# A change to a kernel

A Trainium2 kernel in raw Bass. Each change is traced through the code before it is run; then its result is given, and at the end why.

## The inputs

From the reference program:

~~~python
kernel_name = 'mk_adaln_d2_jaxref_r4_f5cc38'
~~~

The reference program's inputs, by name, type and shape:

~~~text
L0_attn_x: float32 [2, 2048, 256]
L0_attn_ln0_w: float32 [256]
L0_attn_ln0_b: float32 [256]
L0_attn_ln1_w: float32 [256]
L0_attn_ln1_b: float32 [256]
L0_attn_ln2_w: float32 [256]
L0_attn_ln2_b: float32 [256]
L0_attn_time_decay: float32 [256]
L0_attn_time_first: float32 [256]
L0_attn_tmk: float32 [256]
L0_attn_tmv: float32 [256]
L0_attn_tmr: float32 [256]
L0_attn_Wk: float32 [256, 256]
L0_attn_Wv: float32 [256, 256]
L0_attn_Wr: float32 [256, 256]
L0_attn_Wo: float32 [256, 256]
L0_attn_cmk: float32 [256]
L0_attn_cmr: float32 [256]
L0_attn_Wfk: float32 [1024, 256]
L0_attn_Wfr: float32 [256, 256]
L0_attn_Wfv: float32 [256, 1024]
L0_ffn_w1: float32 [1024, 256]
L0_ffn_b1: float32 [1024]
L0_ffn_w2: float32 [256, 1024]
L0_ffn_b2: float32 [256]
L0_c: float32 [2, 256]
L0_wmod: float32 [256, 1536]
L1_attn_wq: float32 [256, 256]
L1_attn_bq: float32 [256]
L1_attn_wk: float32 [256, 256]
L1_attn_bk: float32 [256]
L1_attn_wv: float32 [256, 256]
L1_attn_bv: float32 [256]
L1_attn_wo: float32 [256, 256]
L1_attn_bo: float32 [256]
L1_ffn_gamma_light: float32 [256]
L1_ffn_wq_light: float32 [256, 512]
L1_ffn_wkv_light: float32 [256, 1024]
L1_ffn_wo_light: float32 [512, 256]
L1_ffn_q_routing_token: float32 [256]
L1_ffn_kv_routing_token: float32 [256]
L1_ffn_gamma_heavy: float32 [256]
L1_ffn_wq_heavy: float32 [256, 512]
L1_ffn_wkv_heavy: float32 [1024, 256]
L1_ffn_wo_heavy: float32 [512, 256]
L1_c: float32 [2, 256]
L1_wmod: float32 [256, 1536]
~~~

## The kernel

This version passes the check below. Parts that the changes do not touch are left out, as marked.

~~~python
import math
from contextlib import ExitStack
import numpy as np
import concourse.bass as bass
from concourse import mybir
F32 = mybir.dt.float32
BF16 = mybir.dt.bfloat16
I32 = mybir.dt.int32
ALU = mybir.AluOpType
ACT = mybir.ActivationFunctionType
AX = mybir.AxisListType
P = 128
# ... lines 13 to 17 left out
TT = T // P
CH = 512
CT = CH // P
NC = T // CH
H = 1024
KH = H // P
# ... lines 24 to 29 left out
class Room:
# ... lines 31 to 40 left out
    def sb(self, name, shape, dt=F32):
        return self.stack.enter_context(self.nc.sbuf_tensor(f"{self.name}_{name}", shape, dt))
    def ps(self, name, shape, dt=F32):
        return self.stack.enter_context(self.nc.psum_tensor(f"{self.name}_{name}", shape, dt))
# ... lines 45 to 47 left out
class Early(Room):
# ... lines 49 to 51 left out
    def __enter__(self):
        Room.__enter__(self)
        self.at = {n: self.sb(n, shape) for n, (shape, _) in self.sources.items()}
# ... lines 55 to 57 left out
        for n, (_, source) in self.sources.items():
# ... lines 59 to 61 left out
def blocks(w):
# ... lines 63 to 70 left out
def sweep(eng, step):
    step(None, (0, 0), None)
    step((0, 0), (0, 1), None)
    with eng.Fori(0, NC - 1) as i:
        step((i, 1), (i + 1, 0), (i, 0))
        step((i + 1, 0), (i + 1, 1), (i, 1))
    step((NC - 1, 1), None, (NC - 1, 0))
    step(None, None, (NC - 1, 1))
def flat(ap):
    return ap.rearrange("p a b -> p (a b)")
def row4(row, n=CT):
    return row.unsqueeze(1).broadcast_to([row.shape[0], n, row.shape[1]])
class Norm:
# ... lines 84 to 89 left out
    def stats(self, dve, chain, s, src, src_ready=None):
        for j in range(CT):
            last = dve.bn_stats(self.st[:, s, j], src[:, j])
# ... lines 93 to 115 left out
    def scaled(self, dve, chain, s, out, src, scale, shift):
        for j in range(CT):
            last = dve.scalar_tensor_tensor(out(j), src(j), self.mv[:, s, j, 0:1], scale, ALU.subtract, ALU.mult)
# ... lines 119 to 129 left out
    def apply(self, dve, chain, s, out, src):
# ... lines 131 to 133 left out
        for j in range(CT):
            last = dve.tensor_scalar(out[:, j], src[:, j], self.mv[:, s, j, 0:1], self.rs[:, s, j:j + 1],
                                     ALU.subtract, ALU.mult)
        return last
def transposes(pe, out, src, ident):
    for h in range(KD):
        for j in range(CT):
            last = pe.transpose(out[:, h, j * P:(j + 1) * P], src[:, j, h * P:(h + 1) * P], ident)
    return last
def phase_norms(kit, S, soon):
# ... lines 144 to 146 left out
    with Room(nc, "nrm") as r:
# ... lines 148 to 152 left out
        pT = r.ps("pT", [P, B, KD, CH])
# ... lines 154 to 160 left out
        pR = r.ps("pR", [P, 3, 512])
        pC = r.ps("pC", [P, 32])
# ... lines 163 to 167 left out
        n3_free, n3_ready, turned, h_ready = r.sem("n3_free"), r.sem("n3_ready"), r.sem("turned"), r.sem("h_ready")
        norm = Norm(r)
        x_d = ins["x"].rearrange("(s c j p) d -> s c p j d", s=B, c=NC, p=P)
        with nc.Block() as block:
            @block.sync
            def _(sp):
                for l in range(2):
                    sp.dma_start(cT[:, l], blocks(ins[f"cT{l}"])).then_inc(c_in, 16)
                sp.dma_start(wmod[:, 0], blocks(ins["L0_wmod"])).then_inc(w_in[0], 16)
                sp.dma_start(ident[:], ins["ident"]).then_inc(loads, 16)
                for n, name in enumerate(("ln0_w", "ln0_b")):
                    sp.dma_start(ln0[:, n], ins[name].partition_broadcast(P)).then_inc(loads, 16)
                sp.dma_start(lncol[:], ins["lncol"]).then_inc(loads, 16)
                for s in range(B):
                    sp.wait_ge(x_used, 1)
                    sp.sem_inc(x_used, -1)
                    sp.dma_start(xin[:, s], x_d[s, 0]).then_inc(x_in[s], 16)
                sp.dma_start(wmod[:, 1], blocks(ins["L1_wmod"])).then_inc(w_in[1], 16)
                with sp.Fori(1, NC) as i:
                    for s in range(B):
                        sp.wait_ge(x_used, 1)
                        sp.sem_inc(x_used, -1)
                        sp.dma_start(xin[:, s], x_d[s, bass.ds(i, 1)].rearrange("a p j d -> p (a j) d")).then_inc(x_in[s], 16)
                for e in soon:
                    e.issue(sp)
            @block.gpsimd
            def _(pool):
                pool.memset(hT[:, :, :, 0:1], 0.0).then_inc(zeroed, 1)
# ... lines 196 to 235 left out
            def _(pe):
# ... lines 237 to 258 left out
                with pe.Fori(0, NC) as i:
                    for s in range(B):
# ... lines 261 to 264 left out
                        transposes(pe, pT[:, s], n3[:, s], ident[:]).then_inc(turned, 1)
            @block.scalar
            def _(act):
# ... lines 268 to 283 left out
                for n in range(2 * KD * B):
                    act.activation(rep[:, n], ones[:], ACT.Copy,
# ... lines 286 to 290 left out
                def second_layer():
# ... lines 292 to 295 left out
                    act.activation(cols[:, :, 0], pc[:, :, 0], ACT.Copy)
                    act.activation(cols[:, :, 1], pc[:, :, 1], ACT.Identity, bias=ones[:, 0:1])
                def chunk(i, beside=None):
# ... lines 299 to 303 left out
                    for s in range(B):
                        act.wait_ge(turned, 1)
                        act.sem_inc(turned, -1)
# ... lines 307 to 315 left out
def phase_wkv(kit, S, early):
    nc, ins = kit.nc, kit.ins
    hT, yT = S["hT"], S["hT"]
    with Room(nc, "wkv") as r:
# ... lines 320 to 331 left out
        ps = r.ps("ps", [P, 3, KD, CH])
        consts, mixed = r.sem("consts"), r.sem("mixed")
# ... lines 334 to 338 left out
        with nc.Block() as block:
            @block.scalar
            def _(act):
                early.wait(act)
                act.activation(uw[:, 1], uw[:, 1], ACT.Exp).then_inc(consts, 1)
                act.wait_ge(consts, 5)
                def step(now, following, before):
# ... lines 346 to 360 left out
                    if following:
# ... lines 362 to 364 left out
                        for n in range(2):
                            act.wait_ge(proj_done, 1)
                            act.sem_inc(proj_done, -1)
                            for h in range(KD):
                                last = act.activation(kv[:, s, n, h], ps[:, n, h], ACT.Copy)
# ... lines 370 to 372 left out
                        for h in range(KD):
                            last = act.activation(sr[:, s, h], ps[:, 2, h], ACT.Sigmoid)
                        last.then_inc(ps_free, 1)
                        act.drain().then_inc(kv_ready, 1)
                sweep(act, step)
            @block.tensor
            def _(pe):
                pe.wait_ge(mixed, 1)
                def step(now, following, before):
                    if following:
                        i, s = following
                        for n in range(3):
                            pe.wait_ge(ps_free, 1)
                            pe.sem_inc(ps_free, -1)
                            for o in range(KD):
                                for k in range(KD):
                                    for shift in range(2):
                                        mm = pe.matmul(ps[:, n, o], W[shift][n][:, k, o * P:(o + 1) * P],
                                                       hT[:, k, s, bass.ds(i * CH + 1 - shift, CH)],
                                                       start=(k == shift == 0), stop=(k == KD - 1 and shift == 1))
                            mm.then_inc(proj_done, 1)
                sweep(pe, step)
            @block.vector
            def _(dve):
                dve.wait_ge(consts, 1)
                dve.tensor_scalar(uw[:, 1], uw[:, 1], -1.0, None, ALU.mult).then_inc(consts, 1)
                dve.tensor_scalar(omt[:], tm[:], -1.0, 1.0, ALU.mult, ALU.add).then_inc(consts, 1)
                dve.memset(pp[:, :, :, 0:1], -1e38)
                dve.memset(aa[:, :, :, 0:1], 0.0)
                dve.memset(bb[:, :, :, 0:1], 0.0).then_inc(consts, 1)
                dve.sem_inc(y_ready, 2)
                dve.sem_inc(ps_free, 3)
                dve.wait_ge(consts, 4)
                dve.sem_inc(consts, 1)
# ... lines 407 to 465 left out
                sweep(dve, step)
def phase_channel_mix(kit, S, early, soon):
    nc, ins = kit.nc, kit.ins
    x0, hT, rows, ident = S["x0"], S["hT"], S["rows"], S["ident"]
    with Room(nc, "cmx") as r:
# ... lines 471 to 481 left out
        pA = r.ps("pA", [P, CT, D])
        pT = r.ps("pT", [P, KD, CH])
        pF = r.ps("pF", [P, 2, CH])
        pO = r.ps("pO", [P, 2, 512])
        consts, x_in, x_free = r.sem("consts"), [r.sem("x_in0"), r.sem("x_in1")], r.sem("x_free")
        y_ready, wo_done, pA_free = r.sem("y_ready"), r.sem("wo_done"), r.sem("pA_free")
        n_ready, turned, t_free = r.sem("n_ready"), r.sem("turned"), r.sem("t_free")
# ... lines 489 to 494 left out
        with nc.Block() as block:
            @block.sync
            def _(sp):
                soon.issue(sp)
                with sp.Fori(0, NC) as i:
                    for s in range(B):
                        sp.wait_ge(x_free, 1)
                        sp.sem_inc(x_free, -1)
                        sp.dma_start(xin[:, s], x_d[s, bass.ds(i, 1)].rearrange("a p j d -> p (a j) d")).then_inc(x_in[s], 16)
            @block.scalar
            def _(act):
                early.wait(act)
                act.wait_ge(consts, 1)
                c = Chain(act, a_steps)
                def step(now, following, before):
                    if following:
                        i, s = following
                        for h in range(KD):
                            last = act.activation(yc[:, s, h], hT[:, h, s, bass.ds(i * CH, CH)], ACT.Copy)
# ... lines 514 to 526 left out
                    if following:
                        s = following[1]
                        act.wait_ge(turned, 1)
                        act.sem_inc(turned, -1)
                        c.link(act.activation(h2T[:, s, :, 0:1], h2T[:, s, :, CH:CH + 1], ACT.Copy))
# ... lines 532 to 535 left out
                        for n in range(2):
                            for h in range(KD):
                                last = act.activation(xm[:, s, n, h], h2T[:, s, h, 0:CH], ACT.Copy, scale=omc[:, n, h:h + 1])
# ... lines 539 to 541 left out
                sweep(act, step)
            @block.tensor
            def _(pe):
                early.wait(pe)
                pe.sem_inc(x_free, 2)
                def step(now, following, before):
# ... lines 548 to 578 left out
                    if following:
# ... lines 580 to 584 left out
                        transposes(pe, pT, n2[:, s], ident[:]).then_inc(turned, 1)
# ... lines 586 to 602 left out
                sweep(pe, step)
            @block.vector
            def _(dve):
# ... lines 606 to 608 left out
                dve.memset(norm.eps[:], EPS).then_inc(consts, 1)
# ... lines 610 to 663 left out
                sweep(dve, step)
def binarized(kit, r, S, early, w1T, w2T):
    nc, ins, ident = kit.nc, kit.ins, S["ident"]
    with Room(nc, "bin") as q:
        w = [early.at["w1"], early.at["w2"]]
        sgn = [q.sb(f"s{n}", [P, H // P * D]) for n in range(2)]
        al = [q.sb("al0", [P, KH]), q.sb("al1", [P, KD])]
        ps = q.ps("ps", [P, 4, 4, P])
# ... lines 672 to 678 stand in the diff
            @block.scalar
            def _(act):
# ... lines 681 to 686 stand in the diff
                dve.wait_ge(signed, 2)
                c = Chain(dve, steps)
                for n in range(2):
                    k, m = shape[n]
                    c.link(dve.tensor_reduce(al[n][:], view(w, n), AX.X, ALU.add, apply_absolute_value=True))
                    c.link(dve.tensor_scalar(al[n][:], al[n][:], 1.0 / m, None, ALU.mult))
                    for j in range(k):
                        last = dve.scalar_tensor_tensor(view(sgn, n)[:, j], view(sgn, n)[:, j], al[n][:, j:j + 1],
# ... lines 695 to 711 stand in the diff
                        if g >= 4:
                            pe.wait_ge(freed, g - 3)
                    mm = pe.transpose(ps[:, g % 4, i % 4], view(w, n)[:, k, a * P:(a + 1) * P], ident[:])
                    if i % 4 == 3:
                        mm.then_inc(turned, 1)
def phase_ffn(kit, S, early, soon):
    nc, ins = kit.nc, kit.ins
    x, rows, cols, ident = S["x0"], S["rows"], S["cols"], S["ident"]
    with Room(nc, "ffn") as r:
        w1T = r.sb("w1T", [P, KD, H])
        w2T = r.sb("w2T", [P, KH, D])
        binarized(kit, r, S, early, w1T, w2T)
# ... lines 724 to 730 left out
        pT = r.ps("pT", [P, KD, CH])
        pF = r.ps("pF", [P, 4, CH])
        pO = r.ps("pO", [P, 2, 512])
        loads, consts = r.sem("loads"), r.sem("consts")
        n_ready, turned, t_free, f_ready = r.sem("n_ready"), r.sem("turned"), r.sem("t_free"), r.sem("f_ready")
        w1_done, pF_free, g_ready = r.sem("w1_done"), r.sem("pF_free"), r.sem("g_ready")
        w2_done, o_free, steps = r.sem("w2_done"), r.sem("o_free"), r.sem("steps")
        with nc.Block() as block:
            @block.sync
            def _(sp):
                sp.dma_start(b1[:], ins["b1col"]).then_inc(loads, 16)
                sp.dma_start(b2[:], ins["b2"].partition_broadcast(P)).then_inc(loads, 16)
                soon.issue(sp)
            @block.scalar
            def _(act):
                act.wait_ge(loads, 32)
                act.wait_ge(consts, 1)
                def step(now, following, before):
                    if following:
                        norm.root(act, following[1])
                    if now:
                        s = now[1]
                        for m in range(KH):
                            act.wait_ge(w1_done, 1)
                            act.sem_inc(w1_done, -1)
                            act.activation(g[:, s, m], pF[:, m % 4], ACT.Gelu, bias=b1[:, m:m + 1]).then_inc(pF_free, 1)
                        act.drain().then_inc(g_ready, 1)
                    if following:
                        s = following[1]
                        act.wait_ge(turned, 1)
                        act.sem_inc(turned, -1)
                        for h in range(KD):
                            last = act.activation(fT[:, s, h], pT[:, h], ACT.Identity,
                                                  scale=cols[:, 0, 1, h, s:s + 1], bias=cols[:, 0, 0, h, s:s + 1])
                        last.then_inc(f_ready, 1)
                sweep(act, step)
            @block.tensor
            def _(pe):
                pe.sem_inc(pF_free, 4)
                def step(now, following, before):
                    if now:
# ... lines 772 to 774 left out
                        for m in range(KH):
                            pe.wait_ge(pF_free, 1)
                            pe.sem_inc(pF_free, -1)
                            for k in range(KD):
                                mm = pe.matmul(pF[:, m % 4], w1T[:, k, m * P:(m + 1) * P], fT[:, s, k],
                                               start=(k == 0), stop=(k == KD - 1))
                            mm.then_inc(w1_done, 1)
                    if following:
                        pe.wait_ge(n_ready, 1)
                        pe.sem_inc(n_ready, -1)
                        transposes(pe, pT, n1[:, following[1]], ident[:]).then_inc(turned, 1)
                    if before:
# ... lines 787 to 789 left out
                        for j in range(CT):
                            pe.wait_ge(o_free, 1)
                            pe.sem_inc(o_free, -1)
                            for k in range(KH):
                                mm = pe.matmul(pO[:, j % 2, 0:D], g[:, s, k, j * P:(j + 1) * P], w2T[:, k],
                                               start=(k == 0), stop=(k == KH - 1))
                            mm.then_inc(w2_done, 1)
                sweep(pe, step)
            @block.vector
            def _(dve):
                dve.wait_ge(loads, 32)
                dve.memset(norm.eps[:], EPS).then_inc(consts, 1)
                dve.sem_inc(o_free, 2)
                c = Chain(dve, steps)
                def step(now, following, before):
                    if following:
                        i, s = following
                        norm.stats_at(dve, c, s, x, i * CT + s * TT)
                        norm.apply_at(dve, c, s, n1[:, s], x, i * CT + s * TT).then_inc(n_ready, 1)
                    if before:
                        i, s = before
                        for j in range(CT):
                            dve.wait_ge(w2_done, 1)
                            dve.sem_inc(w2_done, -1)
                            dve.tensor_tensor(o[:, s, j], pO[:, j % 2, 0:D], b2[:], ALU.add).then_inc(o_free, 1)
                        dve.drain()
                        c.link(dve.tensor_tensor(o[:, s], o[:, s], row4(rows[:, 0, s, (3 + GATE) * D:(4 + GATE) * D]), ALU.mult))
                        xc = x[:, bass.ds(i * CT + s * TT, CT)]
                        c.link(dve.tensor_tensor(xc, xc, o[:, s], ALU.add))
                sweep(dve, step)
HA, DA = 16, 16
GH = 4
PAIRS = (0, 0, 0, 1, 1, 2), (0, 1, 2, 0, 1, 0)
KQ = len(PAIRS[0]) * DA
ROWS = KQ + 3
def phase_qkv(kit, S, early):
    nc, ins = kit.nc, kit.ins
    x, cols, ident, V = S["x0"], S["cols"], S["ident"], S["V"]
    with Room(nc, "qkv") as r:
# ... lines 829 to 831 left out
        full = r.sb("full", [P, B, 4, CH])
        piece = r.sb("piece", [P, B, 3, 4, CH], BF16)
        norm = Norm(r)
        pT = r.ps("pT", [P, KD, CH])
        pF = r.ps("pF", [P, 4, CH])
        pV = r.ps("pV", [P, CT, D])
        consts = r.sem("consts")
        n_ready, turned, f_ready = r.sem("n_ready"), r.sem("turned"), r.sem("f_ready")
        qk_done, pF_free, v_done, v_free = r.sem("qk_done"), r.sem("pF_free"), r.sem("v_done"), r.sem("v_free")
        p1_ready, r1_ready, p2_ready, p3_ready = r.sem("p1_ready"), r.sem("r1_ready"), r.sem("p2_ready"), r.sem("p3_ready")
        stored, steps = [r.sem("stored0"), r.sem("stored1")], r.sem("steps")
        with nc.Block() as block:
            @block.sync
            def _(sp):
                def step(now, following, before):
                    if before:
                        i, s = before
                        sp.wait_ge(p3_ready, 1)
                        sp.sem_inc(p3_ready, -1)
                        for n in range(3):
                            for m in range(2):
                                sp.dma_start(S["qk"][m, n, 2 * s:2 * s + 2, :, bass.ds(i * CH, CH)].rearrange("m p t -> p m t"),
                                             piece[:, s, n, 2 * m:2 * m + 2]).then_inc(stored[s], 16)
                sweep(sp, step)
                for s in range(B):
                    sp.wait_ge(stored[s], 96)
            @block.scalar
            def _(act):
                early.wait(act)
                act.wait_ge(consts, 2)
                for s in range(B):
                    act.sem_inc(stored[s], 96)
                def split(s, m):
                    scale = 0.25 if m < 2 else 1.0
                    act.wait_ge(qk_done, 1)
                    act.sem_inc(qk_done, -1)
                    act.activation(full[:, s, m], pF[:, m], ACT.Identity, scale=scale, bias=bqk[:, m // 2, m % 2:m % 2 + 1])
                    act.activation(piece[:, s, 0, m], pF[:, m], ACT.Identity, scale=scale,
                                   bias=bqk[:, m // 2, m % 2:m % 2 + 1]).then_inc(pF_free, 1)
# ... lines 871 to 876 stand in the diff
                        split(now[1], 0)
                        split(now[1], 1)
                    if following:
                        s = following[1]
                        act.wait_ge(turned, 1)
                        act.sem_inc(turned, -1)
                        for h in range(KD):
                            last = act.activation(fT[:, s, h], pT[:, h], ACT.Identity,
                                                  scale=cols[:, 1, 1, h, s:s + 1], bias=cols[:, 1, 0, h, s:s + 1])
                        last.then_inc(f_ready, 1)
                    if now:
                        split(now[1], 2)
                        split(now[1], 3)
# ... lines 890 to 904 stand in the diff
                pe.sem_inc(pF_free, 4)
                def project(s, m):
                    pe.wait_ge(pF_free, 1)
                    pe.sem_inc(pF_free, -1)
                    for k in range(KD):
                        mm = pe.matmul(pF[:, m], W[m // 2][:, k, m % 2 * P:m % 2 * P + P], fT[:, s, k],
                                       start=(k == 0), stop=(k == KD - 1))
                    mm.then_inc(qk_done, 1)
                def step(now, following, before):
# ... lines 914 to 926 left out
                    if following:
                        pe.wait_ge(n_ready, 1)
                        pe.sem_inc(n_ready, -1)
                        transposes(pe, pT, n1[:, following[1]], ident[:]).then_inc(turned, 1)
# ... lines 931 to 933 left out
                sweep(pe, step)
            @block.vector
            def _(dve):
                early.wait(dve)
                dve.tensor_scalar(bqk[:, 0], bqk[:, 0], 0.25, None, ALU.mult).then_inc(consts, 1)
                dve.memset(norm.eps[:], EPS).then_inc(consts, 1)
                dve.sem_inc(v_free, 1)
                c = Chain(dve, steps)
                def step(now, following, before):
# ... lines 943 to 946 left out
                    if now:
# ... lines 948 to 956 left out
                        dve.tensor_tensor(full[:, s], full[:, s], piece[:, s, 0], ALU.subtract).then_inc(r1_ready, 1)
                    if before:
                        s = before[1]
                        dve.wait_ge(p2_ready, 1)
                        dve.sem_inc(p2_ready, -1)
                        dve.tensor_tensor(piece[:, s, 2], full[:, s], piece[:, s, 1], ALU.subtract).then_inc(p3_ready, 1)
                sweep(dve, step)
def phase_attention(kit, S):
    nc, ins = kit.nc, kit.ins
    ident, identb, V, qk = S["ident"], S["identb"], S["V"], S["qk"]
    with Room(nc, "att") as r:
        Q = r.sb("Q", [P, 2, NC, GH, CH], BF16)
        K = r.sb("K", [P, 2, NC, GH, CH], BF16)
        Vg = r.sb("Vg", [P, 2, TT, GH, 32])
# ... lines 971 to 980 left out
        ST = r.ps("ST", [P, 2, 2, CH])
        MX = r.ps("MX", [P, 3, CH])
        OV = r.ps("OV", [P, CH])
# ... lines 984 to 989 left out
        vg_ready, vg_free, steps, consts = r.sem("vg_ready"), r.sem("vg_free"), r.sem("steps"), r.sem("consts")
        chunks = list(range(NC))[::-1]
        def load(sp, i, a, c):
            for t, m in ((Q, 0), (K, 1)):
                for n, x in enumerate(PAIRS[m]):
                    src = qk[m, x, bass.ds(i, 1), 64 * a:64 * a + 64, c * CH:(c + 1) * CH]
                    sp.dma_start(t[DA * n:DA * n + DA, a, c],
                                 src.rearrange("a (h d) t -> d (a h) t", d=DA)).then_inc(in_q[a][c], 16)
        def sp_group(sp, mxg, nxt):
            for c in chunks:
                if mxg is not None:
                    sp.wait_ge(mrow_ready, 1)
                    sp.sem_inc(mrow_ready, -1)
                    for n in range(3):
                        sp.dma_start(Q[KQ + n:KQ + n + 1, mxg[1], c].rearrange("a h (r p) -> a (h r) p", p=P),
# ... lines 1005 to 1011 left out
        def pe_group(pe, eg, mxg, before=None, first=False):
            def scores_t(c, n, e, hh):
                r0 = (n - CT * c) * P if n >= CT * c else 0
                h = 2 * (e % 2) + hh
                mm = pe.matmul(ST[:, e % 2, hh, r0:], K[0:ROWS, eg[1], n // CT, h, n % CT * P:(n % CT + 1) * P],
                               Q[0:ROWS, eg[1], c, h, r0:], start=True, stop=(n < CT * c))
# ... lines 1018 to 1021 left out
            def pv(c, n, e, a):
# ... lines 1023 to 1026 left out
                for h in range(GH):
                    mm = pe.matmul(OV[32 * h:32 * h + 32, r0:], Vg[:, a, n, h], Pr[:, (e + h // 2) % 4, h % 2, r0:],
# ... lines 1029 to 1032 left out
            def maxima(c, n, h):
# ... lines 1034 to 1043 left out
                mm = pe.matmul(bank[:, 0:cols], Q[0:KQ, mxg[1], c, h, rr * P:(rr + 1) * P],
                               K[0:KQ, mxg[1], w, h, 0:cols], start=True, stop=not last)
# ... lines 1046 to 1108 left out
        def act_out(act, c_free):
            act.wait_ge(ov_done, 1)
            act.sem_inc(ov_done, -1)
            act.activation(O[:], OV[:], ACT.Copy).then_inc(o_ready, 1)
            if c_free:
                act.drain().then_inc(qk_free, 1)
        def act_group(act, c_free, before, before_free, last=False):
# ... lines 1116 to 1130 left out
        def dve_group(dve, eg, mxg, before=None, first=False):
# ... lines 1132 to 1161 left out
            def out(c, eg):
                dve.wait_ge(tr_done, 1)
                dve.sem_inc(tr_done, -1)
                turned = MX[:, u[0] % 3].rearrange("p (r h d) -> p r h d", r=CT, h=GH)
                u[0] += 1
                ch.link(dve.reciprocal(rden[:, c % 2], turned[:, :, :, DA]))
                for j in range(CT):
                    last = dve.tensor_tensor(
                        V[:, bass.ds(eg[0], 1), c * CT + j, 64 * eg[1]:64 * eg[1] + 64].rearrange("p a (h d) -> p (a h) d", h=GH),
                        turned[:, j, :, 0:DA],
# ... lines 1172 to 1205 left out
        with nc.Block() as block:
            @block.sync
            def _(sp):
                for a in range(2):
                    for c in chunks:
                        load(sp, 0, a, c)
                sp_group(sp, (0, 0), None)
                with sp.Fori(0, N2 - 1) as i:
                    sp_group(sp, (i, 1), (i + 1, 0))
                    sp_group(sp, (i + 1, 0), (i + 1, 1))
                sp_group(sp, (N2 - 1, 1), None)
            @block.gpsimd
            def _(pool):
                pool.memset(above[:], 0.0).then_inc(consts, 1)
                pool.memset(below[:], 0.0).then_inc(consts, 1)
                pool.wait_ge(consts, 2)
                pool.affine_select(out=above[:], in_=above[:], compare_op=ALU.is_ge, fill=NEG, base=0,
# ... lines 1223 to 1230 stand in the diff
                        pool.wait_ge(vg_free, 1)
                        pool.sem_inc(vg_free, -1)
                        src = V[:, bass.ds(i, 1), :, 64 * a:64 * a + 64].rearrange("p a j n -> p (a j) n")
                        for h in range(GH):
                            last = pool.tensor_copy(Vg[:, a, :, h, 0:DA], src[:, :, h * DA:(h + 1) * DA])
                        last.then_inc(vg_ready, 1)
            @block.scalar
            def _(act):
                act_group(act, True, False, False)
                with act.Fori(0, N2 - 2) as _i:
                    act_group(act, True, True, True)
                    act_group(act, True, True, True)
                act_group(act, True, True, True)
                act_group(act, False, True, True)
                act_group(act, False, True, False, last=True)
            @block.tensor
            def _(pe):
                pe.wait_ge(masks, 2)
                pe.wait_ge(S["identb_ready"], 1)
                pe_group(pe, None, (0, 0), first=True)
                pe_group(pe, (0, 0), (0, 1))
                with pe.Fori(0, N2 - 1) as i:
                    pe_group(pe, (i, 1), (i + 1, 0), before=(i, 0))
                    pe_group(pe, (i + 1, 0), (i + 1, 1), before=(i, 1))
# ... lines 1255 to 1261 stand in the diff
                dve_group(dve, (0, 0), (0, 1))
                with dve.Fori(0, N2 - 1) as i:
                    dve_group(dve, (i, 1), (i + 1, 0), before=(i, 0))
                    dve_group(dve, (i + 1, 0), (i + 1, 1), before=(i, 1))
                dve_group(dve, (N2 - 1, 1), None, before=(N2 - 1, 0))
XW = D + 2
NQ, NKV = 256, 512
R4 = 2 * B
FETCH = 9.0 / 8.0
ITERS = 50
def phase_route_scores(kit, S, soon):
    nc, ins = kit.nc, kit.ins
    x, rows, ident, A, xn, sc = S["x0"], S["rows"], S["ident"], S["V"], S["xn"], S["s4"]
    with Room(nc, "rts") as r:
# ... lines 1276 to 1286 left out
        pT = r.ps("pT", [P, KD, CH])
        pA = r.ps("pA", [P, CT, D])
        loads, consts = r.sem("loads"), r.sem("consts")
        a_ready, turned, aT_ready, a_done, a_free = (r.sem("a_ready"), r.sem("turned"), r.sem("aT_ready"),
                                                     r.sem("a_done"), r.sem("a_free"))
        h_ready, ss_ready, steps, a_read = r.sem("h_ready"), r.sem("ss_ready"), r.sem("steps"), r.sem("a_read")
        with nc.Block() as block:
            @block.sync
            def _(sp):
                sp.dma_start(Wo[:], ins["wo"].rearrange("(k p) n -> p k n", p=P)).then_inc(loads, 16)
                sp.dma_start(bo[:], ins["bo"].partition_broadcast(P)).then_inc(loads, 16)
                for n, name in enumerate(("q_tok", "kv_tok")):
                    sp.dma_start(tok[:, n], ins[name].partition_broadcast(P)).then_inc(loads, 16)
                soon.issue(sp)
            @block.gpsimd
            def _(pool):
                def step(now, following, before):
                    if following:
                        i, s = following
                        pool.wait_ge(a_free, 1)
                        pool.sem_inc(a_free, -1)
                        for m in range(KD):
                            last = pool.tensor_copy(a[:, s, :, m * P:(m + 1) * P].unsqueeze(1),
                                                    A[:, 2 * s + m:2 * s + m + 1, bass.ds(i * CT, CT)])
                        last.then_inc(a_ready, 1)
                sweep(pool, step)
            @block.scalar
            def _(act):
                act.wait_ge(loads, 64)
                act.wait_ge(consts, 1)
                act.sem_inc(a_free, 2)
                def step(now, following, before):
                    if following:
                        s = following[1]
                        act.wait_ge(turned, 1)
                        act.sem_inc(turned, -1)
                        for k in range(KD):
                            last = act.activation(aT[:, s, k], pT[:, k], ACT.Copy)
                        last.then_inc(aT_ready, 1)
                        act.sem_inc(a_free, 1)
                    if now:
                        s = now[1]
                        act.wait_ge(h_ready, 1)
                        act.sem_inc(h_ready, -1)
                        for j in range(CT):
                            last = act.activation(junk2[:, s, j], h[:, s, j], ACT.Square, accum_out=ss[:, s, j:j + 1])
                        act.drain()
                        act.activation(ss[:, s], ss[:, s], ACT.Sqrt).then_inc(ss_ready, 1)
                    if following:
                        norm.root(act, following[1])
                act.preload_act_table_set("sqrt_and_others")
                sweep(act, step)
            @block.tensor
            def _(pe):
                pe.wait_ge(loads, 64)
                def step(now, following, before):
                    if following:
                        pe.wait_ge(a_ready, 1)
                        pe.sem_inc(a_ready, -1)
                        transposes(pe, pT, a[:, following[1]], ident[:]).then_inc(turned, 1)
                        pe.wait_ge(aT_ready, 1)
                        pe.sem_inc(aT_ready, -1)
                        pe.wait_ge(a_read, 1)
                        pe.sem_inc(a_read, -1)
                        s = following[1]
                        for j in range(CT):
                            for k in range(KD):
                                mm = pe.matmul(pA[:, j], aT[:, s, k, j * P:(j + 1) * P], Wo[:, k],
                                               start=(k == 0), stop=(k == KD - 1))
                        mm.then_inc(a_done, 1)
                sweep(pe, step)
            @block.vector
            def _(dve):
                dve.wait_ge(loads, 64)
                dve.memset(norm.eps[:], EPS).then_inc(consts, 1)
# ... lines 1362 to 1396 left out
                sweep(dve, step)
class Descent:
    def __init__(self, r, S):
# ... lines 1400 to 1414 left out
        self.R = r.sb("R", [P, 2, T])
# ... lines 1416 to 1419 left out
        self.consts, self.mt, self.m_ready, self.mb = r.sem("consts"), r.sem("mt"), r.sem("m_ready"), r.sem("mb")
# ... lines 1421 to 1423 left out
    def pool_start(self, pool):
        pool.memset(self.lower[:], 1.0).then_inc(self.consts, 1)
        pool.wait_ge(self.consts, 1)
        pool.affine_select(out=self.lower[:], in_=self.lower[:], compare_op=ALU.is_ge, fill=0.0, base=-1,
                           pattern=[[-1, P]], channel_multiplier=1).then_inc(self.consts, 1)
# ... lines 1429 to 1434 left out
    def dve_start(self, dve, c, bank):
        dve.memset(self.ones[:], 1.0)
        dve.memset(self.cnt[:], 0.0)
        for n, k in enumerate(min(n * FETCH, T) for n in (NQ, NKV)):
# ... lines 1439 to 1474 left out
    def dve_scores(self, dve, c):
# ... lines 1476 to 1485 left out
        dve.wait_ge(self.consts, 2)
# ... lines 1487 to 1496 left out
    def act_row(self, act, bank, n, q):
# ... lines 1498 to 1500 left out
        return act.activation(self.R[:, n % 2, q * CH:(q + 1) * CH], bank, ACT.Copy)
# ... lines 1502 to 1519 left out
def phase_light(kit, S, early):
    nc, ins = kit.nc, kit.ins
    x, xn, rows, ident = S["x0"], S["xn"], S["rows"], S["ident"]
    with Room(nc, "lgt") as r:
# ... lines 1524 to 1536 left out
        pu = r.ps("pu", [P, 4, 512])
        pS = r.ps("pS", [P, 2, HB, P])
        x_ready, x_free, full, free = r.sem("x_ready"), r.sem("x_free"), r.sem("full"), r.sem("free")
# ... lines 1540 to 1552 left out
        def pe_unit(pe, u, s, kind, j):
# ... lines 1554 to 1574 left out
            mm.then_inc(full, 1)
        def act_unit(act, u, s, kind, j):
            act.wait_ge(full, 1)
            act.sem_inc(full, -1)
            src = pu[:, u % 4]
            if kind == "x":
                act.activation(xT[:, j], src, ACT.Copy, scale=gamma[:, j:j + 1]).then_inc(evac["xT"], 1)
# ... lines 1582 to 1584 left out
            else:
                if kind == "q":
                    act.activation(qk[:, 0, s, j], src, ACT.Copy, scale=DH ** -0.5).then_inc(free, 1)
                elif kind == "k":
                    act.activation(qk[:, 1, s, j], src, ACT.Copy).then_inc(free, 1)
                else:
                    act.activation(v[:, s, j], src, ACT.Copy).then_inc(free, 1)
# ... lines 1592 to 1619 left out
        def pe_sum(pe, u):
            pe.wait_ge(free, 1)
            pe.sem_inc(free, -1)
            rt.pe_sum(pe, pu[:, u % 4]).then_inc(full, 1)
        def act_log(act, u):
            act.wait_ge(full, 1)
            act.sem_inc(full, -1)
            rt.act_log(act, pu[:, u % 4])
            act.drain().then_inc(free, 1)
        def pe_row(pe, u, n, q):
            pe.wait_ge(free, 1)
            pe.sem_inc(free, -1)
            rt.pe_row(pe, pu[:, u % 4], n, q).then_inc(full, 1)
        def act_row(act, u, n, q):
            act.wait_ge(full, 1)
            act.sem_inc(full, -1)
# ... lines 1636 to 1639 left out
        def pe_chunk(pe, s, more, nxt, descend, row=None):
            u = 0
            for w in range(CT):
                for half in range(2):
# ... lines 1644 to 1650 left out
                    mm.then_inc(full, 1)
# ... lines 1652 to 1670 left out
                mm.then_inc(full, 1)
# ... lines 1672 to 1685 left out
                mm.then_inc(full, 1)
# ... lines 1687 to 1701 left out
        def act_chunk(act, s, more, nxt, descend, row=None):
            u = 0
            for w in range(CT):
                if descend:
                    rt.act_exp(act)
                for half in range(2):
                    act.wait_ge(full, 1)
                    act.sem_inc(full, -1)
                    last = act.activation(PT[:, 4 * half:4 * half + 4].rearrange("p a b -> p (a b)"), pu[:, u % 4], ACT.Copy)
# ... lines 1711 to 1719 left out
                act.wait_ge(full, 1)
                act.sem_inc(full, -1)
                act.activation(OT[:].rearrange("p a b -> p (a b)"), pu[:, u % 4], ACT.Copy).then_inc(evac["OT"], 1)
# ... lines 1723 to 1735 left out
                act.wait_ge(full, 1)
                act.sem_inc(full, -1)
                act.wait_ge(y_free, 1)
                act.sem_inc(y_free, -1)
                act.activation(y[:, w % 2], pu[:, u % 4, 0:D], ACT.Copy).then_inc(y_ready, 1)
# ... lines 1741 to 1795 left out
        with nc.Block() as block:
            @block.gpsimd
            def _(pool):
                rt.pool_start(pool)
                pool_chunk(pool, 0, 0)
                with pool.Fori(0, NC - 1) as i:
                    pool_chunk(pool, i, 1)
                    pool_chunk(pool, i + 1, 0)
                pool_chunk(pool, NC - 1, 1)
            @block.tensor
            def _(pe):
# ... lines 1807 to 1810 left out
                for u, (kind, j) in enumerate(proj):
# ... lines 1812 to 1827 left out
            def _(act):
# ... lines 1829 to 1832 left out
                for u, (kind, j) in enumerate(proj):
# ... lines 1834 to 1849 left out
            def _(dve):
                c = Chain(dve, steps)
                dve.sem_inc(y_free, 2)
                rt.dve_start(dve, c, pS[:, 1, 0])
                dve_max(dve, c, 0)
                dve_normalise(dve, c, 0)
                for _ in range(AHEAD):
                    rt.dve_sum(dve)
                    rt.dve_step(dve, c)
                with dve.Fori(0, UP) as i:
                    dve_chunk(dve, c, 0, i, True, True)
                    dve_chunk(dve, c, 1, i, True, True)
                rt.dve_scores(dve, c)
                for n in range(R4):
                    dve_chunk(dve, c, n % 2, UP + n // 2, n < R4 - 1, False, n)
                dve.tensor_reduce(S["rank"][:], rt.cnt[:], AX.X, ALU.add)
def phase_heavy(kit, S, out_d):
# ... lines 1867 to 1870 left out
    with Room(nc, "hvy") as r:
# ... lines 1872 to 1895 left out
        pu = r.ps("pu", [P, 8, 512])
        loads, iota_in, consts, g_ready, g_free = r.sem("loads"), r.sem("iota_in"), r.sem("consts"), r.sem("g_ready"), r.sem("g_free")
        gathered, x_ready, full, free = r.sem("gathered"), r.sem("x_ready"), r.sem("full"), r.sem("free")
# ... lines 1899 to 1901 left out
        gs_ready, gs_free, turned, GT_ready = r.sem("gs_ready"), r.sem("gs_free"), r.sem("turned"), r.sem("GT_ready")
# ... lines 1903 to 1915 left out
        with nc.Block() as block:
            @block.sync
            def _(sp):
                sp.dma_start(iota[:], ins["iota"].partition_broadcast(P)).then_inc(iota_in, 16)
                sp.dma_start(gamma[:], ins["ghcol"]).then_inc(loads, 16)
                for w, name in ((Wq, "wq_heavy"), (Wkv, "wkv_heavy"), (Wo, "wo_heavy")):
                    sp.dma_start(w[:], blocks(ins[name])).then_inc(loads, 16)
                o_v = out_d.rearrange("(c j p) d -> c p j d", j=CT, p=P)
                with sp.Fori(0, B) as b:
                    with sp.Fori(0, NC) as c:
                        sp.wait_ge(out_ready, 1)
                        sp.sem_inc(out_ready, -1)
                        sp.dma_start(o_v[bass.ds(b * NC + c, 1)].rearrange("a p j d -> p (a j) d"),
                                     x[:, bass.ds(b * TT + c * CT, CT)]).then_inc(stored, 16)
                        sp.wait_ge(stored, 16)
                        sp.sem_inc(stored, -16)
            @block.tensor
            def _(pe):
                pe.wait_ge(consts, 1)
# ... lines 1935 to 1937 left out
                with pe.Fori(0, B) as b:
# ... lines 1939 to 1955 left out
                    for h in range(KD):
                        for first, n in ((TQ, TK), (0, TQ)):
# ... lines 1958 to 1961 left out
                            mm.then_inc(full, 1)
# ... lines 1963 to 1966 left out
                    for kind, j in [(n, j) for n in ("q", "k", "v") for j in range(CT)]:
# ... lines 1968 to 1979 left out
                        mm.then_inc(full, 1)
# ... lines 1981 to 1985 left out
                    for e in range(E):
# ... lines 1987 to 1993 left out
                        mm.then_inc(full, 1)
# ... lines 1995 to 2017 left out
                    mm.then_inc(full, 1)
# ... lines 2019 to 2023 left out
                    def turn(c):
# ... lines 2025 to 2029 left out
                        mm.then_inc(turned, 1)
# ... lines 2031 to 2048 left out
            def _(act):
                act.wait_ge(loads, 64)
                with act.Fori(0, B) as b:
                    act.wait_ge(gathered, 1)
                    act.sem_inc(gathered, -1)
                    act.activation(X[:], pu[:, 0:NG, 0:XW], ACT.Copy).then_inc(x_ready, 1)
                    u = 0
                    for h in range(KD):
                        for lo, hi in ((NQ, NQ + NKV), (0, NQ)):
                            act.wait_ge(full, 1)
                            act.sem_inc(full, -1)
                            act.activation(xT[:, h, lo:hi], pu[:, u % NU, 0:hi - lo], ACT.Copy,
# ... lines 2061 to 2063 left out
                    for kind, j in [(n, j) for n in ("q", "k", "v") for j in range(CT)]:
                        act.wait_ge(full, 1)
                        act.sem_inc(full, -1)
                        if kind == "q":
                            last = act.activation(qT[:, j], pu[:, u % NU, 0:NQ], ACT.Copy, scale=DH ** -0.5)
                        elif kind == "k":
                            last = act.activation(kT[:, j], pu[:, u % NU], ACT.Copy)
                        else:
                            last = act.activation(v[:, j], pu[:, u % NU], ACT.Copy, scale=X[:, TQ + j, D + 1:D + 2])
# ... lines 2073 to 2085 left out
                    for e in range(E):
# ... lines 2087 to 2089 left out
                        act.wait_ge(full, 1)
                        act.sem_inc(full, -1)
                        act.activation(PT[:, h % 2, :, qt * P:(qt + 1) * P],
                                       pu[:, u % NU].rearrange("p (j n) -> p j n", j=TK), ACT.Copy).then_inc(free, 1)
# ... lines 2094 to 2097 left out
                        if qt == TQ - 1 and h % 2:
                            act.wait_ge(o_full, 1)
                            act.sem_inc(o_full, -1)
                            act.activation(OT[:, h // 2], pu[:, 7, 0:NQ], ACT.Copy).then_inc(o_free, 1)
                    act.drain().then_inc(OT_ready, 1)
                    act.wait_ge(full, 1)
                    act.sem_inc(full, -1)
                    for j in range(TQ):
                        last = act.activation(Y[:, j], pu[:, u % NU, j * D:(j + 1) * D], ACT.Copy, scale=X[:, j, D:D + 1])
                    act.drain().then_inc(y_ready, 1)
                    act.sem_inc(free, 1)
                    for c in range(NC):
                        act.wait_ge(turned, 1)
                        act.sem_inc(turned, -1)
                        act.activation(GT[:, c % 2], pu[:, 0:TQ], ACT.Copy).then_inc(GT_ready, 1)
            @block.vector
            def _(dve):
                dve.memset(zero[:], 0.0).then_inc(consts, 1)
# ... lines 2116 to 2169 left out
def two_layers(nc, ins, out_d):
    with ExitStack() as ctx:
        kit = Kit(nc, ins, ctx)
        def sb(name, shape, dt=F32):
            return ctx.enter_context(nc.sbuf_tensor(name, shape, dt))
        S = {
# ... lines 2176 to 2183 left out
            "qk": nc.dram_tensor("qk_pieces", [2, 3, 2 * B, P, T], BF16, kind="Internal").ap(),
# ... lines 2185 to 2187 left out
        with Early(nc, "cmw", {
            "Wo": (square, blocks(ins["WoT"])), "Wfk": ([P, KD, H], blocks(ins["WfkT"])),
            "Wfv": ([P, KH, D], blocks(ins["WfvT"])), "Wfr": (square, blocks(ins["WfrT"])),
# ... lines 2191 to 2266 left out
~~~

## The check

Each version is built for the chip and then run in the instruction-level simulator with its race detector on. The run must end, and the outputs must be finite and agree with the reference within bounds. A version can fail by a data race, a semaphore race, a deadlock, NaN or inf, wrong values, a read of memory that it has not written, or a refusal by the build. The simulator fills memory that was never written with NaN and refuses most reads of bytes that still belong to an earlier tile. The race detector takes semaphore waits and drains, with what follows from them, as order. Queue order serves between TensorE's matmuls and transposes, except in the row-tile case below; on another engine it does not order a compute instruction's write after an earlier compute instruction's read, whatever the distance. It also counts as data races, when nothing orders them, two engines on one PSUM bank and 32-partition quadrant, reads included; two matmuls from different row tiles of one tiling mode into one bank and quadrant; and two Pool instructions in which different Q7 cores both read or both write the same 16 partitions, the cores being counted from each operand's start partition. A wait on an engine's compute instruction covers its earlier compute instructions. Most reads of SBUF or PSUM bytes last written under another tensor's name are refused, padding included.

## Change 1, to the kernel above

~~~diff
--- before.py
+++ after.py
@@ -672,7 +672,7 @@
         signed, ready, turned, freed, steps = (q.sem("signed"), q.sem("ready"),
                                                        q.sem("turned"), q.sem("freed"), q.sem("steps"))
         shape = [(KH, D), (KD, H)]
-        blocks = [(n, a, k) for n in range(2) for a in range(shape[n][1] // P) for k in range(shape[n][0])]
+        parts = [(n, a, k) for n in range(2) for a in range(shape[n][1] // P) for k in range(shape[n][0])]
         def view(t, n):
             return t[n][:].rearrange("p (k m) -> p k m", k=shape[n][0]) if t is sgn else t[n][:]
         with nc.Block() as block:
@@ -681,6 +681,12 @@
                 early.wait(act)
                 for n in range(2):
                     act.activation(view(sgn, n), w[n][:], ACT.Sign).then_inc(signed, 1)
+                for g in range(len(parts) // 4):
+                    act.wait_ge(turned, g + 1)
+                    n, a, k = parts[4 * g]
+                    src = ps[:, g % 4].rearrange("p a b -> p (a b)")
+                    out = w1T[:, a, k * P:(k + 4) * P] if n == 0 else w2T[:, a:a + 2].rearrange("p a b -> p (a b)")
+                    act.activation(out, src, ACT.Copy).then_inc(freed, 1)
             @block.vector
             def _(dve):
                 early.wait(dve)
@@ -695,17 +701,9 @@
                                                         view(w, n)[:, j], ALU.mult, ALU.subtract)
                     c.link(last)
                     dve.tensor_tensor(w[n][:], w[n][:], view(sgn, n), ALU.add).then_inc(ready, 1)
-                for g in range(len(blocks) // 4):
-                    dve.wait_ge(turned, g + 1)
-                    n, a, k = blocks[4 * g]
-                    out = (w1T, w2T)[n]
-                    if n == 0:
-                        dve.tensor_copy(out[:, a, k * P:(k + 4) * P], ps[:, g % 4].rearrange("p a b -> p (a b)")).then_inc(freed, 1)
-                    else:
-                        dve.tensor_copy(out[:, a:a + 2].rearrange("p a b -> p (a b)"), ps[:, g % 4].rearrange("p a b -> p (a b)")).then_inc(freed, 1)
             @block.tensor
             def _(pe):
-                for i, (n, a, k) in enumerate(blocks):
+                for i, (n, a, k) in enumerate(parts):
                     g = i // 4
                     if i % 4 == 0:
                         pe.wait_ge(ready, n + 1)
@@ -871,6 +869,11 @@
                 def step(now, following, before):
                     if following:
                         norm.root(act, following[1])
+                    if before:
+                        s = before[1]
+                        act.wait_ge(r1_ready, 1)
+                        act.sem_inc(r1_ready, -1)
+                        act.activation(piece[:, s, 1], full[:, s], ACT.Copy).then_inc(p2_ready, 1)
                     if now:
                         act.wait_ge(stored[now[1]], 96)
                         act.sem_inc(stored[now[1]], -96)
@@ -890,15 +893,6 @@
                         act.drain().then_inc(p1_ready, 1)
                 act.preload_act_table_set("sqrt_and_others")
                 sweep(act, step)
-            @block.gpsimd
-            def _(pool):
-                def step(now, following, before):
-                    if now:
-                        s = now[1]
-                        pool.wait_ge(r1_ready, 1)
-                        pool.sem_inc(r1_ready, -1)
-                        pool.tensor_copy(piece[:, s, 1], full[:, s]).then_inc(p2_ready, 1)
-                sweep(pool, step)
             @block.tensor
             def _(pe):
                 early.wait(pe)
@@ -1223,8 +1217,11 @@
                                    pattern=[[-1, P]], channel_multiplier=1).then_inc(masks, 1)
                 pool.affine_select(out=below[:], in_=below[:], compare_op=ALU.is_ge, fill=NEG, base=0,
                                    pattern=[[1, P]], channel_multiplier=-1).then_inc(masks, 1)
-                pool.memset(Vg[:], 1.0).then_inc(consts, 1)
-                pool.wait_ge(consts, 3)
+                pool.drain()
+                pool.memset(K[KQ:ROWS], 1.0)
+                pool.drain()
+                pool.memset(Vg[:], 1.0)
+                pool.drain()
                 pool.sem_inc(vg_free, 2)
                 with pool.Fori(0, N2) as i:
                     for a in range(2):
@@ -1255,7 +1252,6 @@
                 pe_group(pe, (N2 - 1, 1), None, before=(N2 - 1, 0))
             @block.vector
             def _(dve):
-                dve.memset(K[KQ:ROWS], 1.0)
                 dve.tensor_copy(identb[:], ident[:]).then_inc(S["identb_ready"], 1)
                 dve.sem_inc(mx_free, 3)
                 dve_group(dve, None, (0, 0), first=True)
~~~

### Trace

1. The hunks in order.
 - `binarized`: local `blocks` becomes `parts`. ACT gains the copies of `ps` (four banks) into `w1T`/`w2T`, with waits on `turned` and increments of `freed`. DVE loses that loop.
 - `phase_qkv`: ACT gains, under `before`, the copy `full[:, s]` to `piece[:, s, 1]`, waiting on `r1_ready` and raising `p2_ready`. The Pool program that did this is removed.
 - `phase_attention`, Pool: `K[KQ:ROWS]` is now set here. `Vg` is set between drains, and the third `consts` increment and its wait go.
 - `phase_attention`, DVE: the `K` memset goes.

2. Rename. Do other readers of local `blocks` remain? The users were the group loop and `enumerate(blocks)`; both now say `parts`. The lines of `binarized` are all printed, and none uses the old name afterwards.

3. `binarized` indices, with D = 256.
 - n = 0 has a in 0..1 and k in 0..7. Group 0 is a=0, k=0..3, and its output is `w1T[:, 0, 0:512]`. Group 3 is a=1, k=4..7, giving `w1T[:, 1, 512:1024]`.
 - n = 1 has a in 0..7 and k in 0..1. Group 4 holds (0,0),(0,1),(1,0),(1,1), and its output is `w2T[:, 0:2]` flattened, 512 elements. Group 7 is `w2T[:, 6:8]`.
 - Source and output are both 512 fp32 per partition, and each source is one 2 KiB bank. ScalarE may read PSUM fp32 and write SBUF.

4. `binarized` waits. ACT issues both Sign instructions before its loop, so DVE's `wait_ge(signed, 2)` is met without the loop.
 - PE raises `turned` once per four transposes, and ACT reads bank g % 4 at `turned >= g + 1`.
 - PE at g = 4 waits `freed >= 1`, which is ACT's group 0, the same bank. At g = 7 it waits `freed >= 4`, which is group 3. ACT's groups 0..3 need nothing from PE's groups 4..7, so no cycle forms.
 - ACT on bank g % 4 while PE writes another bank is no collision. The outputs are read by PE in a later `nc.Block()`, as they were when DVE wrote them. The copies' values do not change, since fp32 goes to fp32.

5. `phase_qkv`: counts. DVE raises `r1_ready` once per `now`; ACT consumes one per `before`. `sweep` gives 2·NC of each.
 - First trip `(None,(0,0),None)`: neither. Second: DVE raises one for (0,0). Third: ACT consumes it. The last step `(None,None,(NC-1,1))` consumes the last one. The only consumer of `r1_ready` is now ACT.
 - `p2_ready` is raised once by ACT and taken once by DVE in the same step.

6. Can the new ACT wait close a cycle? At a middle step, ACT runs `norm.root(following)`, then the new wait, then the splits.
 - The token comes from DVE's previous step, which needs ACT's previous `p1_ready`, issued already. `norm.root` depends on DVE statistics of this step, issued after that same DVE work, so the new wait adds no later dependency.
 - DVE waits for `p2_ready` under `before`, after its `now` part, by which time ACT has passed the copy. In the tail steps without `following`, the token still comes from the preceding DVE step. PE's V lines there are left out, but they serve the step already under way.

7. `phase_qkv`: memory. ACT reads `full[:, s]` after `r1_ready`, whose instruction wrote it. Its write of `piece[:, s, 1]` follows the `stored[s]` wait of 96 taken one step earlier for that s, so the old six DMAs have finished.
 - ACT rewrites `full[:, s]` two steps after filling it. Its own read is followed by `p2_ready`, the DVE subtraction, `p3_ready`, the SP DMAs and `stored[s]`, which ACT waits on. That closes the write after read even though queue order alone would not.
 - `split` writes the other s meanwhile. Copy to bf16 is a ScalarE operation; the Trainium skill, "ScalarE: Activation LUTs", puts copy in every table set, so the preloaded set still serves.

8. Attention, Pool cores. KQ = 6·16 = 96 and ROWS = 99. Counted from the operand's start partition, the new memset on 96..98 belongs to core 0, whereas `below` and `Vg`, starting at 0, have core 6 on 96..111. Is that a Pool-to-Pool race?
 - `pool.drain()` stands after the second `affine_select`, after the `K` memset and after the `Vg` memset. Each pair is separated, and the check counts drains as order. `K` is SBUF bf16, legal for a Pool memset.

9. `consts`. Pool raises it twice and waits for 2 before the selects. The third increment and its wait disappear together. No printed attention line waits for 3 elsewhere. Writing `Vg[..., 0:DA]` after the ones is ordered by the third drain.

10. `K` rows 96..98 against DMA: `load` writes partitions DA·n..DA·n+15 with n ≤ 5, hence 0..95. No overlap.

11. `K` rows 96..98 against PE. `scores_t` reads `K[0:ROWS]`, first in `pe_group(pe, (0, 0), (0, 1))`. Formerly `identb_ready`, raised by DVE after the memset, covered it. Now that wait covers only DVE, and `wait_ge(masks, 2)` covers Pool only up to the selects, which precede the memset.
 - The opening `pe_group(pe, None, (0, 0))` runs maxima, which read `K[0:KQ]`, rows 0..95, so it needs nothing new.
 - The remaining edge is `vg_ready`, raised by the Pool copies after all three drains. Any wait on it covers the `K` memset. Group (0,0) must take it before its first `pv`; whether before its first `scores_t` lies in lines left out (1046 to 1108). If taken on entering the group, the order holds; if only at `pv`, the first scores race.

12. Could waiting for `vg_ready` at group start hang? `vg_free` starts at 2 on Pool itself, so groups (0,0) and (0,1) are filled with no help from PE. That source is intact.

13. Weighing. Steps 2 to 10 close on printed lines. The riskiest access is PE's read of `K[96:99]` in group (0,0). The available edge is `last.then_inc(vg_ready, 1)`, behind the drains, provided PE takes it at group entry. The memset sits after the masks and before `Vg`, so the edge for `Vg` carries it too. The forecast is a pass, with a data race on these rows as the main alternative.

Verdict before the run: it passes the check (chance of passing: 60 in 100).

### Result

The version passed the check.

## Why change 1 passed

A near version failed with a data race:

~~~text
RaceCondition: Serialization hazard (Pool instruction with Q7 core 6 writing SBUF partitions 96-111 then Pool instruction with Q7 core 0 writing SBUF partitions 96-111): the earlier instruction is Pool instruction #10 and engine Pool is only synchronized with Pool instructions through #7 when the current instruction issues; two Q7 cores both reading, or both writing, the same 16 SBUF partitions at the same time can corrupt data and hang the Pool engine (seen on trn2 hardware). Make the Pool engine wait for the earlier instruction's completion before it issues the current one.
Earlier instruction:
[cut]
~~~

From that version to this one:

~~~diff
--- before.py
+++ after.py
@@ -1218,5 +1218,7 @@
                 pool.affine_select(out=below[:], in_=below[:], compare_op=ALU.is_ge, fill=NEG, base=0,
                                    pattern=[[1, P]], channel_multiplier=-1).then_inc(masks, 1)
+                pool.drain()
                 pool.memset(K[KQ:ROWS], 1.0)
+                pool.drain()
                 pool.memset(Vg[:], 1.0)
                 pool.drain()
~~~

The place that could most easily break is Pool's new `pool.memset(K[KQ:ROWS], 1.0)`. KQ is 6·16 = 96 and ROWS is 99, so the operand starts at partition 96. Counted from that start, Q7 core 0 writes partitions 96 to 98. The `affine_select` on `below` before it and the memset of `Vg` after it start at partition 0, so there core 6 writes 96 to 111.

The rule comes from the check and the message: two Q7 cores both writing the same 16 partitions need Pool to wait for the earlier instruction's completion. Here `pool.drain()` stands before and after the `K` memset, and a third follows the `Vg` memset.

The near version lacks exactly the first two drains. Its message names core 6 and then core 0 on 96-111, with Pool synchronized only through #7 while the earlier instruction is #10. The later one is therefore the `K` memset, and #10 is likely the `affine_select` on `below`. The drain before the `K` memset prevents that pair. The drain after it separates core 0's write from core 6's write of `Vg`; no run shows that pair failing by itself.

PE's read of `K[0:ROWS]` is ordered too, as the pass shows, but the wait that does it is in lines left out.

On a chip. No chip run of this version is shown, and a pass in the simulator leaves that open.

The trace in hindsight. Step 8 decided it: cores counted from the start partition, 0 against 6 on 96 to 111, with a drain between each pair. The near version's message confirms that pairing.

Recounted and right: eight groups with outputs of 512 fp32, `freed` at 1 for g = 4 and 4 for g = 7, one `r1_ready` per `now` and one per `before`, and K's loads on rows 0..95.

Steps 11 and 12 rested on left-out lines, where `vg_ready` is taken; step 6 leaned in part on DVE and PE lines not printed. The result settles the doubt that "the first scores race", and shows that no hang arises.

To carry over. When Pool instructions with operands of different start partitions are placed side by side, recount which Q7 core takes each 16 partitions from each operand's start, and look for a drain or completion wait between every pair whose cores differ. When a memset moves to another engine, find which semaphore now carries it to its reader.
